# A change to a kernel

A Trainium2 kernel in raw Bass. Each change is traced through the code before it is run; then its result is given, and at the end why.

## The inputs

From the reference program:

~~~python
kernel_name = 'mk_vit_tower_d1_tok_img256_r4_f95d22'
~~~

The reference program's inputs, by name, type and shape:

~~~text
x: float32 [4, 64, 64, 64]
L0_tok_qkv_w: float32 [192, 64]
L0_tok_qkv_b: float32 [192]
L0_tok_proj_w: float32 [64, 64]
L0_tok_proj_b: float32 [64]
L0_attn_in_W: float32 [128, 64]
L0_attn_in_b: float32 [128]
L0_attn_A_W: float32 [2, 128, 128]
L0_attn_B_W: float32 [2, 128, 128]
L0_attn_B_b: float32 [2, 128]
L0_attn_C_W: float32 [2, 128, 128]
L0_attn_C_b: float32 [2, 128]
L0_attn_D_W: float32 [2, 128, 128]
L0_attn_D_b: float32 [2, 128]
L0_attn_ln_w: float32 [2, 128]
L0_attn_ln_b: float32 [2, 128]
L0_attn_out_W: float32 [64, 128]
L0_attn_out_b: float32 [64]
L0_ffn_route_id: int32 [64]
L0_ffn_Wi: float32 [128, 64]
L0_ffn_bi: float32 [128]
L0_ffn_Wr: float32 [2, 16, 128, 128]
L0_ffn_br: float32 [2, 16, 128]
L0_ffn_Ws: float32 [2, 1, 128, 128]
L0_ffn_bs: float32 [2, 1, 128]
L0_ffn_Wo: float32 [64, 128]
L0_ffn_bo: float32 [64]
~~~

## The kernel

This version passes the check below. Parts that the changes do not touch are left out, as marked.

~~~python
import numpy as np
import concourse.bass as bass
from concourse import mybir
from contextlib import ExitStack
class Names:
    pass
BATCH, ROWS, COLS, FEAT = 4, 64, 64, 64
HALF = 2
BROWS = (BATCH // HALF) * ROWS
WIN = 8
NPOS = WIN * WIN
HEADS, HD = 8, 8
PAIRS = (BROWS // WIN) * (COLS // WIN)
TILES = BROWS // WIN
PPT = PAIRS // TILES
HID = 128
LAYERS = 2
EXPERTS = 16
# ... lines 19 to 21 left out
SEGS = 64
# ... lines 23 to 25 left out
NT = 512
C_IDENT, C_CENT64, C_MEAN64, C_CENT128, C_MEAN128 = (128 * n for n in range(5))
C_STACK = 640
# ... lines 29 to 32 left out
def shape_constants():
# ... lines 34 to 44 left out
    half = HD // 2
# ... lines 46 to 58 left out
 W_D0, W_D1, W_S0, W_S1) = range(20)
NW = 20
(V_BQ, V_BK, V_BV, V_PROJ, V_IN, V_BB0, V_BB1, V_CB0, V_CB1, V_DB0, V_DB1, V_LW0, V_LW1, V_LB0, V_LB1,
 V_OUT, V_FI, V_BO, V_BS0, V_BS1, V_BR) = range(21)
NV = V_BR + LAYERS * EXPERTS
(D_PROJ, D_C0, D_C1, D_B1, D_OUT) = range(5)
def at_least(eng, sem, count):
    if isinstance(count, int) and count <= 0:
        return
    eng.wait_ge(sem, count)
# ... lines 69 to 78 left out
def stand_apart(eng, sem):
    eng.sem_inc(sem, 1)
def program(nc, a, out):
    F32, I32 = mybir.dt.float32, mybir.dt.int32
    ctx = ExitStack()
    with ctx:
        def sb(name, shape, dt=F32):
            return ctx.enter_context(nc.sbuf_tensor(name, shape, dt))
        def sem(name):
            return ctx.enter_context(nc.semaphore(name))
        m = Names()
        m.nc, m.a, m.out, m.sem, m.F32, m.I32 = nc, a, out, sem, F32, I32
        m.ALU, m.ACT, m.AX = mybir.AluOpType, mybir.ActivationFunctionType, mybir.AxisListType
        m.apart = sem("apart")
        m.const = sb("const", [128, C_END])
        m.wt = sb("wt", [128, NW, 128])
        m.experts = sb("experts", [128, LAYERS, EXPERTS + 1, HID + 1])
        m.route = sb("route", [1, SEGS], I32)
        m.entry = sb("entry", [128, BATCH, ROWS + 1])
        m.vec = sb("vec", [128, 64])
        m.dvec = sb("dvec", [128, 12])
        m.eps = sb("eps", [128, 1])
        m.h = sb("h", [128, BROWS, COLS])
        m.big1 = sb("big1", [128, CHUNKS * COLS])
        m.big2 = sb("big2", [128, CHUNKS * COLS])
        m.bank = [ctx.enter_context(nc.psum_tensor(f"bank{n}", [128, NT], F32)) for n in range(8)]
        m.agree = sb("agree", [128, 1])
        m.ones = sb("ones", [128, 1])
        m.flag = sb("flag", [1, 1], I32)
        m.ring = sb("ring", [128, 2, NT])
        m.warm = m.ring[:, 0, :].rearrange("p (k n) -> p k n", n=CHUNKS)
        m.gap = m.ring[:, 1, 0:CHUNKS]
        m.mean_r = sb("mean_r", [128, 2, 128], mybir.dt.float32r)
        m.halves = sb("halves", [128, 2, 2, NT], mybir.dt.float32r)
# ... lines 113 to 216 stand in the diff
            pool.memset(m.ones[:, :], 1.0)
# ... lines 218 to 259 stand in the diff
            dve.memset(B.v_aug[:, :, :, :, :], 0.0).then_inc(zeroed, 1)
            dve.wait_ge(zeroed, 3)
            v_heads = B.v_aug.rearrange("p a b (c k) d -> p (a b) c k d", k=2)
            for k in range(2):
                dve.memset(v_heads[64 * k:64 * k + 64, :, :, k, HD], 1.0)
# ... lines 265 to 280 stand in the diff
            dve.tensor_scalar(valid2, route_f, float(EXPERTS), None, ALU.is_lt).then_inc(route, 1)
            dve.wait_ge(route, 3)
            dve.tensor_tensor(valid, valid, valid2, ALU.mult).then_inc(route, 1)
            dve.wait_ge(route, 4)
            dve.scalar_tensor_tensor(route_f, route_f, -float(EXPERTS), valid, ALU.add, ALU.mult).then_inc(route, 1)
            dve.wait_ge(route, 5)
            dve.tensor_scalar(m.route[:, :], route_f, float(EXPERTS), None, ALU.add)
            dve.wait_ge(small_out, 1)
            dve.wait_ge(weights, NGW)
            for l in range(LAYERS):
                shared = m.vec[:, V_BS0 + l:V_BS0 + l + 1]
                dve.tensor_scalar(m.experts[:, l, 0:EXPERTS, HID:HID + 1],
                                  m.vec[:, V_BR + l * EXPERTS:V_BR + (l + 1) * EXPERTS].unsqueeze(2),
# ... lines 294 to 307 stand in the diff
    sums = {D_PROJ: [(ident, v(V_PROJ)), (w(W_PROJ), v(V_BV))],
            D_C0: [(cent, v(V_CB0)), (cent, v(V_DB0))],
# ... lines 310 to 321 stand in the diff
        v = m.big2[:, cur[0]:cur[0] + n]
        cur[0] += n
        assert cur[0] <= CHUNKS * COLS
        if len(shape) == 1:
            return v
        names = "abcde"[:len(shape)]
        return v.rearrange("p (" + " ".join(names) + ") -> p " + " ".join(names),
                           **{c: s for c, s in zip(names, shape)})
    B.x_now = buf(2, PPT, 2, NPOS)
    B.rot = buf(4, NT)
    B.q_bd = buf(2, PPT, 128)
    B.k_rot = buf(2, PPT, NPOS)
    B.k_mask = buf(4, HEADS, NPOS)
    B.shifted = buf(2, HEADS, NPOS)
    B.probs = buf(2, NT)
    B.probs_t = buf(2, 4, 128)
    B.v_aug = buf(2, PPT * HALF, HEADS, HD + 1)
    B.top = buf(2, HEADS)
    B.inv = buf(4, HEADS)
    B.o_bd = buf(PPT, 128)
    B.o_t = buf(NT)
    return B
def window_attention(m, B):
    nc, sem, ALU, ACT, AX = m.nc, m.sem, m.ALU, m.ACT, m.AX
    x_now, rot, q_bd, k_rot, k_mask, shifted = B.x_now, B.rot, B.q_bd, B.k_rot, B.k_mask, B.shifted
    probs, probs_t, v_aug, top, inv, o_bd, o_t = B.probs, B.probs_t, B.v_aug, B.top, B.inv, B.o_bd, B.o_t
    b_s, b_pt, b_o, b_h = m.bank[0:2], m.bank[2:4], m.bank[4:6], m.bank[7]
# ... lines 349 to 359 stand in the diff
    S.swapped, S.sin_done, S.cos_done = (sem("at_" + n) for n in ("swapped", "sin_done", "cos_done"))
    S.q_ready, S.krot, S.kmask, S.scores, S.maxed = (sem("at_" + n) for n in ("q_ready", "krot", "kmask", "scores", "maxed"))
    S.shifted, S.probs, S.pt, S.pt_copied, S.av = (sem("at_" + n) for n in ("shifted", "probs", "pt", "pt_copied", "av"))
    S.inv, S.normed, S.ot, S.ot_copied, S.proj = (sem("at_" + n) for n in ("inv", "normed", "ot", "ot_copied", "proj"))
    S.h, = (sem("at_" + n) for n in ("h",))
    def over_tiles(eng, tile):
# ... lines 366 to 368 left out
        with eng.Fori(1, (TILES - 2) // 2) as u:
            tile(u * 2 + 1, 1, "mid")
            tile(u * 2 + 2, 0, "mid")
        tile(TILES - 1, (TILES - 1) % 2, "last")
        tile(TILES, TILES % 2, "drain")
    def flags(kind):
        return kind != "drain", kind in ("first", "mid"), kind != "first"
# ... lines 376 to 385 stand in the diff
                    elif n < 3:
                        at_least(pe, S.copied, t * 2 + n)
                    else:
                        at_least(pe, S.v_copied, t * 4 + 2)
                if n < 2:
                    pe.matmul(b_x[:, :], m.wt[:, (W_Q, W_K)[n], :], x_now[:, par, :, 0, :],
                              start=True, stop=True).then_inc(S.x_mm, 1)
                else:
                    for k in range(4):
                        pr = 4 * (n - 2) + k
                        tok = x_now[:, par, pr, :, :].rearrange("p a n -> p (a n)")
                        last = pe.matmul(b_x[:, 128 * k:128 * k + 128], tok, m.wt[:, W_V, :], start=True, stop=True)
                    last.then_inc(S.x_mm, 1)
# ... lines 399 to 403 left out
            def turn_experts(groups):
                for g in groups:
                    l, e = fours[g]
                    if g < 3:
                        pe.wait_ge(*((S.shifted, PAIRS) if g < 2 else (S.v_copied, 4 * TILES)))
                    else:
                        pe.wait_ge(S.added, g - 2)
                    pe.wait_ge(experts_in[l], 16)
                    for n in range(4):
                        last = pe.transpose(b_e[g % 3][:, 128 * n:128 * n + 128], m.experts[:, l, e + n, 0:HID],
                                            cst(C_IDENT, 128))
                    last.then_inc(S.turned, 1)
            def tile(t, par, kind):
                now, nxt, prev = flags(kind)
                for j in range(PPT):
# ... lines 419 to 426 left out
                    if prev and j == 4:
                        at_least(pe, S.normed, t * 8)
                        at_least(pe, S.h, t - 1)
                        for pr in range(PPT):
                            last = pe.matmul(b_h[:, NPOS * pr:NPOS * (pr + 1)], o_bd[:, pr, :], cst(C_STACK, NPOS),
                                             start=True, stop=True)
                        last.then_inc(S.ot, 1)
                    if (now and j >= 1) or (prev and j < 1):
                        at_least(pe, S.probs, i)
                        at_least(pe, S.pt_copied, i - 2)
                        for c in range(4):
                            last = pe.transpose(b_pt[(j + 1) % 2][:, 128 * c:128 * c + 128],
                                                probs[:, (j + 1) % 2, 128 * c:128 * c + 128], cst(C_IDENT, 128))
                        last.then_inc(S.pt, 1)
                    if (now and j >= 2) or (prev and j < 2):
# ... lines 442 to 448 left out
                        dst = bo_psum[(jj % 4) // 2][:, jj % 2, 0:144].rearrange("p (h k d) -> p h k d", h=HALF, k=4)
                        for c in range(4):
                            last = pe.matmul(dst[:, :, c, :], probs_t[:, j % 2, c, :],
                                             v_aug[:, vpar, HALF * jj:HALF * jj + 2, 2 * c:2 * c + 2, :]
                                             .rearrange("p a h d -> p a (h d)"), start=True, stop=True)
                        last.then_inc(S.av, 1)
# ... lines 455 to 462 stand in the diff
            scores(0, 0, 0)
# ... lines 464 to 469 stand in the diff
                dve.stream_shuffle(rot[:, 2 * n + 1, :], rot[:, 2 * n, :], [f ^ 1 for f in range(32)])\
                    .then_inc(S.swapped, 1)
                dve.wait_ge(S.swapped, t * 2 + n + 1)
                term = rot[:, 2 * n + 1, :].rearrange("p (w n) -> p w n", n=NPOS)
                dve.tensor_tensor(term, term, table((C_SINQ, C_SINK)[n]), ALU.mult).then_inc(S.sin_done, 1)
            def tile(t, par, kind):
                now, nxt, prev = flags(kind)
                for j in range(PPT):
                    i = t * PPT + j
                    if now:
# ... lines 480 to 485 left out
                        dve.tensor_tensor(shifted[:, j % 2], sc, top[:, j % 2, :].unsqueeze(2)
                                          .broadcast_to([128, HEADS, NPOS]), ALU.subtract).then_inc(S.shifted, 1)
                    if (now and j in (4, 6)) or (prev and j in (0, 2)):
# ... lines 489 to 496 left out
                        for p, (s, c) in enumerate(halves):
                            dve.reciprocal(inv[s, 2 * b:2 * b + 2, :], outs[p][:, :, :, HD]).then_inc(S.inv, 1)
                        for p, (s, c) in enumerate(halves):
                            dve.wait_ge(S.inv, n0 + 1 + p)
                            dve.tensor_tensor(
                                o_bd[s, jj:jj + 2, 64 * p:64 * p + 64].rearrange("p n (h d) -> p n h d", d=HD),
# ... lines 503 to 522 stand in the diff
                at_least(act, S.krot if n else S.q_ready, t if n else t * 2)
                act.activation(rot[:, 2 * n, :], b_x[:, :], ACT.Identity, bias=m.vec[:, V_BQ + n:V_BQ + n + 1])\
                    .then_inc(S.copied, 1)
            def v_copy(t, par, n):
                at_least(act, S.x_mm, t * 4 + 3 + n)
                b_x = first_banks[2 + n] if isinstance(t, int) and t == 0 else m.bank[6]
                at_least(act, S.av, t * PPT - PPT)
                src = b_x[:, :].rearrange("p (a c k d) -> p a c k d", a=8, c=4, k=2)
                dst = v_aug[:, par, 8 * n:8 * n + 8, :, :].rearrange("p a (c k) d -> p a c k d", k=2)
                for k in range(2):
                    s = slice(64 * k, 64 * k + 64)
                    act.activation(dst[s, :, :, k, 0:HD], src[s, :, :, k, :], ACT.Copy).then_inc(S.v_copied, 1)
            def tile(t, par, kind):
                now, nxt, prev = flags(kind)
                for j in range(PPT):
# ... lines 538 to 543 left out
                    if (now and j >= 1) or (prev and j < 1):
                        at_least(act, S.pt, i)
# ... lines 546 to 553 stand in the diff
                        at_least(act, S.ot, t)
                        at_least(act, S.proj, t - 1)
                        act.activation(o_t, b_h[:, :], ACT.Copy).then_inc(S.ot_copied, 1)
                    if prev and j == 7:
                        at_least(act, S.proj, t)
# ... lines 559 to 564 stand in the diff
                v_copy(0, 0, n)
            over_tiles(act, tile)
        @block.gpsimd
        def _(pool):
            def mask(i, par, jj):
                at_least(pool, S.scores, i - 3)
                pool.tensor_tensor(k_mask[:, jj % 4], k_rot[:, par, jj, :].unsqueeze(1).broadcast_to([128, HEADS, NPOS]),
# ... lines 572 to 577 left out
            def add_q(t, par):
# ... lines 579 to 582 left out
                for p in range(HALF):
                    s = slice(64 * p, 64 * p + 64)
                    at_least(pool, S.q_ready, t * 2 + p)
                    pool.tensor_tensor(q_bd[s, par, :, 64 * p:64 * p + 64],
                                       rot[s, 0, :].rearrange("p (w n) -> p w n", n=NPOS),
                                       rot[s, 1, :].rearrange("p (w n) -> p w n", n=NPOS), ALU.add).then_inc(S.q_ready, 1)
                at_least(pool, S.q_ready, t * 2 + 2)
            def add_k(t, par):
# ... lines 591 to 593 left out
                pool.tensor_tensor(k_rot[:, par].rearrange("p w n -> p (w n)"), rot[:, 2, :], rot[:, 3, :],
                                   ALU.add).then_inc(S.krot, 1)
                pool.wait_ge(S.krot, t + 1)
            def tile(t, par, kind):
                now, nxt, prev = flags(kind)
                for j in range(PPT):
# ... lines 600 to 608 left out
                    elif nxt:
                        mask(i + 3, 1 - par, j + 3 - PPT)
# ... lines 611 to 614 left out
            for jj in range(3):
                mask(jj, 0, jj)
# ... lines 617 to 629 stand in the diff
    for n in range(2):
        last = pe.matmul(bank, m.mean_r[:, which, :], m.halves[:, n, slot, :], start=(n == 0), stop=(n == 1))
    return last
def norm_and_project(m, kind):
    sem, ALU, ACT = m.sem, m.ALU, m.ACT
    m.x1 = m.big1[:, :].rearrange("p (c n) -> p c n", n=CHUNKS)
    m.y = m.big2[:, CHUNKS * COLS - BROWS * COLS:]
# ... lines 637 to 640 left out
    N.centred, N.squared, N.variance, N.log, N.rstd = (sem(f"{kind}_" + n) for n in ("centred", "squared", "variance", "log", "rstd"))
    N.scaled, N.product, N.copied0, N.copied1 = (sem(f"{kind}_" + n) for n in ("scaled", "product", "copied0", "copied1"))
    N.summed, N.added, N.rounded, N.rest = (sem(f"{kind}_" + n) for n in ("summed", "added", "rounded", "rest"))
    b_c, b_v, b_x = m.bank[0:4], m.bank[4:6], m.bank[6:8]
    w = lambda c: m.const[:, c:c + 128]
    project, add = kind == "in", kind == "ffn"
    def over_tiles(eng, slot):
        over_slots(eng, TILES, slot, 3 if add else 2, 1 if project else 0)
    with m.nc.Block() as block:
        @block.tensor
        def _(pe):
            def out_product(t, q):
                at_least(pe, N.added, t - 1)
                for p in range(HALF):
                    last = pe.matmul(b_x[q % 2][:, :], m.wt[:, W_OUT0 + p, :],
                                     m.x1[:, :, bass.ds(t * WIN + p * BROWS, WIN)],
                                     start=(p == 0), stop=(p == HALF - 1))
                last.then_inc(N.summed, 1)
# ... lines 659 to 668 left out
            def in_product(t, q):
# ... lines 670 to 672 left out
                for p in range(HALF):
                    half = slice(64 * p, 64 * p + 64)
                    pe.matmul(b_x[p][:, :], m.wt[half, W_IN, :], u[half, q % 2, :], start=True, stop=True)\
                        .then_inc(N.product, 1)
            def slot(s, q):
# ... lines 678 to 690 left out
        def _(act):
            def slot(s, q):
# ... lines 693 to 702 left out
                if project and within(s - 1, TILES):
                    at_least(act, N.product, s * 2 - 1)
                    dst, src = copy_in(s - 1, 0)
                    act.activation(dst, src, ACT.Identity, bias=m.vec[:, V_IN:V_IN + 1]).then_inc(N.copied0, 1)
# ... lines 707 to 709 left out
        def _(dve):
            def slot(s, q):
# ... lines 712 to 719 left out
                if within(s, TILES):
# ... lines 721 to 723 left out
                    dst = u[:, q % 2, :] if project else m.y[:, bass.ds(s * NT, NT)]
                    dve.tensor_tensor(dst, b_c[q][:, :], rstd[:, q % 2, :], ALU.mult).then_inc(N.scaled, 1)
# ... lines 726 to 730 left out
                if project and within(s - 1, TILES):
                    at_least(dve, N.product, s * 2)
                    dst, src = copy_in(s - 1, 1)
                    dve.tensor_scalar(dst, src, m.vec[:, V_IN:V_IN + 1], None, ALU.add).then_inc(N.copied1, 1)
            over_tiles(dve, slot)
def recurrence(m, layer):
    sem, ALU, ACT = m.sem, m.ALU, m.ACT
    x1 = m.x1
    hs = m.hs = m.big2[:, :].rearrange("p (c n) -> p c n", n=CHUNKS)
    GROUPS, GB = 2, BATCH // 2
    GC = CHUNKS // GROUPS
# ... lines 742 to 744 left out
    bank = [[m.bank[2 * g + k][:, 0:GC] for k in range(2)] for g in range(GROUPS)]
# ... lines 746 to 755 left out
    MAIN = COLS + 1
    with m.nc.Block() as block:
        @block.vector
        def _(dve):
            dve.memset(warm[1], 0.0).then_inc(cleared, 1)
            for g in range(GROUPS):
                dve.wait_ge(stepped[g], WARM + MAIN)
                dve.tensor_tensor(by_row(m.gap[:, cols[g]]), by_row(hs[:, COLS - 1, cols[g]]), ending[g],
                                  ALU.subtract).then_inc(compared, 1)
            dve.wait_ge(compared, GROUPS)
            dve.tensor_tensor(m.gap, m.gap, m.gap, ALU.mult).then_inc(compared, 1)
            dve.wait_ge(compared, GROUPS + 1)
            dve.tensor_scalar(m.gap, m.gap, TOL * TOL, None, ALU.is_le).then_inc(compared, 1)
            dve.wait_ge(compared, GROUPS + 2)
            dve.tensor_reduce(m.agree[:, :], m.gap.rearrange("p (b r) -> p b r", r=ROWS)[:, :, 0:ROWS - 1],
                              m.AX.XY, ALU.min).then_inc(compared, 1)
            dve.wait_ge(counted, 1)
            dve.tensor_copy(m.flag[:, :], m.bank[7][0:1, 0:1])
# ... lines 774 to 803 left out
        def _(pe):
# ... lines 805 to 823 left out
        def _(act):
            act.preload_act_table(ACT.Tanh)
            with act.Fori(0, WARM // 2) as u:
                for k in range(2):
                    for g in range(GROUPS):
                        act.wait_ge(summed[g], u * 2 + (k + 1))
                        act.activation(warm[k][:, cols[g]], bank[g][k], ACT.Tanh, bias=bias).then_inc(stepped[g], 1)
            for g in range(GROUPS):
                act.wait_ge(stepped[g], WARM)
                act.activation(ending[g], by_row(warm[1][:, cols[g]]), ACT.Copy).then_inc(stepped[g], 1)
            main_states(act, summed, stepped, WARM)
    with m.nc.Block() as block:
        @block.tensor
        def _(pe):
            agreeing = pe.value_load(m.flag[0:1, 0:1], min_val=0, max_val=128)
            with pe.If(agreeing < 128):
                with pe.Fori(0, ROWS - 1) as rep:
                    for g in range(GROUPS):
                        at = rep * MAIN + 1
                        pe.wait_ge(again_stepped[g], at)
                        step_b(pe, g, 0, 0)
                    main_pass(pe, again_summed, again_stepped, rep * MAIN)
        @block.scalar
        def _(act):
            agreeing = act.value_load(m.flag[0:1, 0:1], min_val=0, max_val=128)
            with act.If(agreeing < 128):
                with act.Fori(0, ROWS - 1) as rep:
                    for g in range(GROUPS):
                        act.activation(ending[g], by_row(hs[:, COLS - 1, cols[g]]), ACT.Copy)\
                            .then_inc(again_stepped[g], 1)
                    main_states(act, again_summed, again_stepped, rep * COLS)
                    for g in range(GROUPS):
                        act.wait_ge(again_stepped[g], rep * MAIN + MAIN)
def mix_and_norm(m, layer):
    sem, ALU, ACT = m.sem, m.ALU, m.ACT
# ... lines 859 to 872 left out
        def _(pe):
            def slot(s, q):
                if within(s, STEPS):
                    at_least(pe, M.rest, s + 1)
                    at_least(pe, M.log, s - 1)
                    mean_product(m, pe, b_v[q % 2][:, :], 1, q % 2).then_inc(M.variance, 1)
                if within(s + 2, STEPS):
                    y = b_y[(q + 2) % 4][:, :]
                    at_least(pe, M.written, s - 1)
                    pe.matmul(y, w_c, hs[:, bass.ds((s + 2) * NT, NT)], start=True, stop=False)
                    pe.matmul(y, w_d, x[:, bass.ds((s + 2) * NT, NT)], start=False, stop=True).then_inc(M.mixed, 1)
            over_tiles(pe, slot)
        @block.scalar
        def _(act):
            def slot(s, q):
                if within(s, STEPS):
                    at_least(act, M.variance, s + 1)
                    at_least(act, M.written, s - 1)
                    act.activation(rstd[q % 2], b_v[q % 2][:, :], ACT.Ln, bias=m.eps[:, :]).then_inc(M.log, 1)
                    act.wait_ge(M.log, s + 1)
                    act.activation(rstd[q % 2], rstd[q % 2], ACT.Exp, scale=-0.5).then_inc(M.rstd, 1)
                if within(s + 2, STEPS):
                    at_least(act, M.mixed, s + 3)
                    at_least(act, M.rest, s + 1)
                    act.activation(square[:, q % 2, :], b_y[(q + 2) % 4][:, :], ACT.Square, bias=bias).then_inc(M.squared, 1)
            act.preload_act_table_set("natural_log_exp_and_others")
            over_tiles(act, slot)
        @block.vector
        def _(dve):
            def slot(s, q):
                if within(s + 1, STEPS):
                    at_least(dve, M.squared, s + 2)
                    at_least(dve, M.variance, s)
                    q1 = (q + 1) % 2
                    dve.tensor_copy(m.halves[:, 0, q1, :], square[:, q1, :]).then_inc(M.rounded, 1)
                    at_least(dve, M.rounded, s + 2)
                    dve.tensor_tensor(m.halves[:, 1, q1, :], square[:, q1, :], m.halves[:, 0, q1, :].bitcast(m.F32),
                                      ALU.subtract).then_inc(M.rest, 1)
                if within(s, STEPS):
                    at_least(dve, M.rstd, s + 1)
                    dve.scalar_tensor_tensor(x[:, bass.ds(s * NT, NT)], b_y[q][:, :], bias, rstd[q % 2],
                                             ALU.add, ALU.mult).then_inc(M.written, 1)
            over_tiles(dve, slot)
def routed_ffn(m):
    sem, ALU, ACT = m.sem, m.ALU, m.ACT
# ... lines 918 to 926 left out
    RING = 4
# ... lines 928 to 937 left out
    R.final, R.turned, R.result = (sem("ffn_" + n) for n in ("final", "turned", "result"))
# ... lines 939 to 989 left out
        def _(act):
            def unit(t, q):
                par = q % 2
                u = t * 2 + par
                if runs(u, 0):
                    at_least(act, R.mm1, u + 1)
                    at_least(act, R.mm2, u - 1)
                    act.activation(act1[:, par, :], b1[par][:, :], ACT.Relu, bias=m.vec[:, V_FI:V_FI + 1]).then_inc(R.relu1, 1)
                if runs(u, 1):
                    at_least(act, R.mm2, u)
                    at_least(act, R.mm3, u - 2)
                    for s in range(2):
                        c = slice(SEG * s, SEG * s + SEG)
                        last = act.activation(act2[:, 1 - par, c], b2[1 - par][:, c], ACT.Relu,
                                              bias=expert[:, 0, (q - 1) % RING, s, HID:HID + 1])
                    last.then_inc(R.relu2, 1)
            over_units(act, unit)
# ... lines 1007 to 1033 left out
        def _(pool):
            def unit(t, q):
                par = q % 2
                u = t * 2 + par
                if runs(u, 0):
                    at_least(pool, R.relu3, u - RING + 1)
                    if not isinstance(u, int):
                        stand_apart(pool, m.apart)
                    for s in range(2):
                        e = pool.value_load(m.route[0:1, bass.ds(t * 2 + (par * SEGS // 2 + s), 1)],
                                            min_val=0, max_val=EXPERTS)
                        pool.tensor_copy(expert[:, :, q, s, :],
                                         m.experts[:, :, bass.ds(e, 1), :].rearrange("p l a c -> p l (a c)"))\
                            .then_inc(R.expert, 1)
            over_units(pool, unit)
        @block.sync
        def _(sp):
            def unit(t, q):
                if q % 2 == 1 and runs(t * 2 + 1, 5):
                    slot = q // 2
                    at_least(sp, R.result, t - 1)
                    stand_apart(sp, m.apart)
                    for p in range(HALF):
                        sp.dma_start(out[bass.ds((t - 2) * NT + p * BROWS * COLS, NT), :]
                                     .rearrange("(i s) f -> i (s f)", s=4), result[:, slot, p]).then_inc(stored[slot], 16)
            over_units(sp, unit)
            for slot in range(2):
                sp.wait_ge(stored[slot], TILES * 16)
# ... lines 1062 to 1081 left out
~~~

## The check

Each version is built for the chip and then run in the instruction-level simulator with its race detector on. The run must end, and the outputs must be finite and agree with the reference within bounds. A version can fail by a data race, a semaphore race, a deadlock, NaN or inf, wrong values, a read of memory that it has not written, or a refusal by the build. The simulator fills memory that was never written with NaN and refuses most reads of bytes that still belong to an earlier tile.

## Change 1, to the kernel above

~~~diff
--- before.py
+++ after.py
@@ -113,104 +113,39 @@
         buffers = attention_buffers(m)
         prepare(m, buffers)
         window_attention(m, buffers)
+        fold_weights(m)
         norm_and_project(m, "in")
         for layer in range(LAYERS):
             recurrence(m, layer)
             mix_and_norm(m, layer)
         norm_and_project(m, "ffn")
         routed_ffn(m)
+def row_of(vector):
+    return vector.rearrange("(a n) -> a n", a=1)
 def prepare(m, B):
-    a, sem, ALU, ACT = m.a, m.sem, m.ALU, m.ACT
-    rows = m.ring[0:64, 0, 0:128]
-    x_tok = m.big1[:, 0:HALF * COLS * FEAT].rearrange("p (c h f) -> p c h f", h=HALF, f=FEAT)
-    m.x_t = m.big1[:, HALF * COLS * FEAT:2 * HALF * COLS * FEAT].rearrange("p (w n) -> p w n", n=NPOS)
+    a, sem, ALU = m.a, m.sem, m.ALU
+    m.rows = m.ring[0:64, 0, 0:128]
     ident = m.const[:, C_IDENT:C_IDENT + 128]
-    m.route_raw = m.ring[0:1, 1, 0:SEGS].bitcast(m.I32)
     zeroed, const_in, attn_in, vec_in = (sem(n) for n in ("zeroed", "const_in", "attn_in", "vec_in"))
     turned, taken, small, small_out = (sem(n) for n in ("turned", "taken", "small", "small_out"))
-    flipped, by_dve, by_act, m.rest_in = (sem(n) for n in ("flipped", "flip_dve", "flip_act", "rest_in"))
-    XCH = 8
-    x_in = [sem(f"x_in{n}") for n in range(XCH)]
-    NG = COLS // 4
-    n_attn, n_vec, n_rest = [0], [0], [0]
-    weights, route = sem("weights"), sem("route")
     m.x_ready = [sem(f"at_x_ready{n}") for n in range(2)]
-    route_f, valid, valid2 = (m.ring[0:1, 1, SEGS * n:SEGS * (n + 1)] for n in (1, 2, 3))
-    jobs = [(m.wt[:, n, :], ident, False) for n in range(W_FIN0, W_C0)]
-    jobs += [(m.wt[:, n, :], m.const[:, C_CENT128:C_CENT128 + 128], n >= W_D0) for n in range(W_C0, W_S0)]
-    jobs += [(m.wt[:, n, :], ident, True) for n in (W_S0, W_S1)]
-    NGW = len(jobs) // 4
-    def load(eng, slot, src, rows_at=0, cols_at=0, into=None):
-        n, c = src.shape
-        dst = m.wt[rows_at:rows_at + n, slot, cols_at:cols_at + c]
-        if slot <= W_PROJ:
-            eng.dma_start(dst, src).then_inc(attn_in, 16)
-            n_attn[0] += 16
-        else:
-            eng.dma_start(dst, src).then_inc(m.rest_in, 16)
-            n_rest[0] += 16
-    def flip_dest(g):
-        wc, j0 = (4 * g) // WIN, (4 * g) % WIN
-        v = m.x_t.rearrange("p (t w) (i j) -> p w j t i", w=WIN, j=WIN)
-        return v[:, wc, j0:j0 + 4, :, :]
-    def flip_src(g):
-        return m.bank[4 + g % 4][:, :].rearrange("p (j t i) -> p j t i", j=4, i=WIN)
     with m.nc.Block() as block:
         @block.sync
         def _(sp):
+            for t in range(2):
+                load_x(m, B, sp, t, t)
             sp.wait_ge(zeroed, 2)
             for p in range(HALF):
-                for n, slot in enumerate((W_Q, W_K, W_V)):
-                    load(sp, slot, a["L0_tok_qkv_w"][64 * n:64 * n + 64, :], 64 * p, 64 * p)
-                load(sp, W_PROJ, a["L0_tok_proj_w"], 64 * p, 64 * p)
-            def vector(row, src, at=0):
-                c = src.shape[1]
-                sp.dma_start(rows[row:row + src.shape[0], at:at + c], src).then_inc(vec_in, 16)
-                n_vec[0] += 16
-            for p in range(HALF):
-                for n, row in enumerate((V_BQ, V_BK, V_BV)):
-                    vector(row, a["L0_tok_qkv_b"][64 * n:64 * n + 64].rearrange("(a n) -> a n", a=1), 64 * p)
-                vector(V_PROJ, a["L0_tok_proj_b"].rearrange("(a n) -> a n", a=1), 64 * p)
-                vector(V_OUT, a["L0_attn_out_b"].rearrange("(a n) -> a n", a=1), 64 * p)
-                vector(V_BO, a["L0_ffn_bo"].rearrange("(a n) -> a n", a=1), 64 * p)
-            for row, name in ((V_IN, "L0_attn_in_b"), (V_FI, "L0_ffn_bi")):
-                vector(row, a[name].rearrange("(a n) -> a n", a=1))
-            for row, name in ((V_BB0, "B_b"), (V_CB0, "C_b"), (V_DB0, "D_b"), (V_LW0, "ln_w"), (V_LB0, "ln_b")):
-                vector(row, a["L0_attn_" + name])
-            vector(V_BS0, a["L0_ffn_bs"].rearrange("l s h -> (l s) h"))
-            vector(V_BR, a["L0_ffn_br"].rearrange("l e h -> (l e) h"))
-            for p in range(HALF):
-                load(sp, W_IN, a["L0_attn_in_W"], 0, 64 * p)
-                load(sp, W_FIN0 + p, a["L0_ffn_Wi"], 0, 64 * p)
-                load(sp, W_OUT0 + p, a["L0_attn_out_W"], 64 * p, 0)
-            load(sp, W_FOUT, a["L0_ffn_Wo"])
-            for l in range(LAYERS):
-                for slot, name in ((W_A0, "A_W"), (W_B0, "B_W"), (W_C0, "C_W"), (W_D0, "D_W")):
-                    load(sp, slot + l, a["L0_attn_" + name][l])
-                load(sp, W_S0 + l, a["L0_ffn_Ws"][l, 0])
-            sp.dma_start(m.route_raw, a["L0_ffn_route_id"].rearrange("(a n) -> a n", a=1)).then_inc(m.rest_in, 16)
-            n_rest[0] += 16
-            sp.wait_ge(by_dve, 2 * NG)
-            sp.wait_ge(by_act, 2 * NG)
-            for t in range(2):
-                load_x(m, B, sp, t, t)
+                half = slice(64 * p, 64 * p + 64)
+                sp.dma_start(m.wt[half, W_Q:W_V + 1, half], a["L0_tok_qkv_w"].rearrange("(n r) c -> r n c", n=3))\
+                    .then_inc(attn_in, 16)
+                sp.dma_start(m.wt[half, W_PROJ, half], a["L0_tok_proj_w"]).then_inc(attn_in, 16)
+                sp.dma_start(m.rows[V_BQ:V_BV + 1, half], a["L0_tok_qkv_b"].rearrange("(n c) -> n c", n=3))\
+                    .then_inc(vec_in, 16)
+                sp.dma_start(m.rows[V_PROJ:V_PROJ + 1, half], row_of(a["L0_tok_proj_b"])).then_inc(vec_in, 16)
         @block.scalar
         def _(act):
             act.dma_start(m.const[:, :], a["consts"]).then_inc(const_in, 16)
-            for n in range(XCH):
-                for p in range(HALF):
-                    c = slice(COLS // XCH * n, COLS // XCH * (n + 1))
-                    act.dma_start(x_tok[:, c, p, :], a["x"][2 * p:2 * p + 2, :, c, :].rearrange("b r c f -> (b r) c f"))\
-                        .then_inc(x_in[n], 16)
-            for g in range(1, NG, 2):
-                act.wait_ge(flipped, g + 1)
-                for j in range(4):
-                    act.activation(flip_dest(g)[:, j], flip_src(g)[:, j], ACT.Copy).then_inc(by_act, 1)
-            for g in range(NGW):
-                act.wait_ge(turned, g + 2)
-                at = W_FIN0 + 4 * g
-                act.activation(m.wt[:, at:at + 4, :].rearrange("p n c -> p (n c)"), m.bank[4 + g][:, :], ACT.Copy)\
-                    .then_inc(weights, 1)
         @block.gpsimd
         def _(pool):
             pool.memset(m.eps[:, :], EPS)
@@ -218,42 +153,19 @@
         @block.tensor
         def _(pe):
             pe.wait_ge(const_in, 16)
-            for g in range(NG):
-                if g % (NG // XCH) == 0:
-                    pe.wait_ge(x_in[g // (NG // XCH)], 16 * HALF)
-                if g >= 4:
-                    pe.wait_ge(by_dve if g % 2 == 0 else by_act, 4 * ((g - 4) // 2 + 1))
-                for n in range(4):
-                    last = pe.transpose(m.bank[4 + g % 4][:, 128 * n:128 * n + 128],
-                                        x_tok[:, 4 * g + n, :, :].rearrange("p h f -> p (h f)"), ident)
-                last.then_inc(flipped, 1)
-            pe.wait_ge(attn_in, n_attn[0])
-            for n, (w, mv) in enumerate(((W_Q, ident), (W_K, ident), (W_V, ident), (W_PROJ, ident))):
-                last = pe.matmul(m.bank[0][:, 128 * n:128 * n + 128], m.wt[:, w, :], mv, start=True, stop=True)
+            pe.wait_ge(attn_in, 16 * 2 * HALF)
+            for n, w in enumerate((W_Q, W_K, W_V, W_PROJ)):
+                last = pe.transpose(m.bank[0][:, 128 * n:128 * n + 128], m.wt[:, w, :], ident)
             last.then_inc(turned, 1)
-            pe.wait_ge(vec_in, n_vec[0])
-            pe.matmul(m.bank[2][:, 0:64], rows, ident[0:64, 0:64], start=True, stop=True).then_inc(small, 1)
-            pe.wait_ge(m.rest_in, n_rest[0])
-            pe.wait_ge(by_dve, 2 * NG)
-            pe.wait_ge(by_act, 2 * NG)
-            for g in range(NGW):
-                for n, (w, mv, plus) in enumerate(jobs[4 * g:4 * g + 4]):
-                    dst = m.bank[4 + g][:, 128 * n:128 * n + 128]
-                    if mv is ident and not plus:
-                        last = pe.transpose(dst, w, ident)
-                        continue
-                    last = pe.matmul(dst, w, mv, start=True, stop=not plus)
-                    if plus:
-                        last = pe.matmul(dst, ident, mv, start=False, stop=True)
-                last.then_inc(turned, 1)
+            pe.wait_ge(vec_in, 16 * 2 * HALF)
+            pe.matmul(m.bank[2][:, 0:64], m.rows, ident[0:64, 0:64], start=True, stop=True).then_inc(small, 1)
             pe.wait_ge(taken, 1)
             pe.wait_ge(small_out, 1)
-            pe.wait_ge(weights, NGW)
-            product_sums(m, pe, m.bank[3]).then_inc(small, 1)
+            product_sums(m, pe, m.bank[3], (D_PROJ,)).then_inc(small, 1)
         @block.vector
         def _(dve):
             dve.memset(m.wt[:, 0:W_IN, :], 0.0).then_inc(zeroed, 1)
-            dve.memset(rows, 0.0).then_inc(zeroed, 1)
+            dve.memset(m.rows, 0.0).then_inc(zeroed, 1)
             dve.memset(m.entry[:, :, 0:1], 0.0)
             dve.memset(B.q_bd[:, :, :, :], 0.0)
             dve.memset(B.o_bd[:, :, :], 0.0)
@@ -265,16 +177,80 @@
             dve.wait_ge(const_in, 16)
             for n, c in enumerate((C_MEAN64, C_MEAN128)):
                 dve.tensor_copy(m.mean_r[:, n, :], m.const[:, c:c + 128])
-            for g in range(0, NG, 2):
-                dve.wait_ge(flipped, g + 1)
-                for j in range(4):
-                    dve.tensor_copy(flip_dest(g)[:, j], flip_src(g)[:, j]).then_inc(by_dve, 1)
             dve.wait_ge(turned, 1)
-            quad = lambda b, n: b[:, 0:128 * n].rearrange("p (n c) -> p n c", c=128)
-            dve.tensor_copy(m.wt[:, W_Q:W_PROJ + 1, :], quad(m.bank[0], 4)).then_inc(taken, 1)
+            dve.tensor_copy(m.wt[:, W_Q:W_PROJ + 1, :].rearrange("p n c -> p (n c)"), m.bank[0][:, :]).then_inc(taken, 1)
             dve.wait_ge(small, 1)
             dve.tensor_copy(m.vec[:, :], m.bank[2][:, 0:64]).then_inc(small_out, 1)
-            dve.wait_ge(m.rest_in, n_rest[0])
+            dve.wait_ge(small, 2)
+            dve.tensor_copy(m.dvec[:, D_PROJ:D_PROJ + 1], m.bank[3][:, D_PROJ:D_PROJ + 1])
+def load_x(m, B, sp, t, par):
+    for p in range(HALF):
+        src = m.a["x"][2 * p:2 * p + 2].rearrange("b r c f -> (b r c) f")[bass.ds(t * NT, NT), :]
+        sp.dma_start(B.x_tok[:, par, :, p, :], src.rearrange("(n q) f -> q n f", q=128)).then_inc(m.x_ready[par], 16)
+def load_rest(m, sp):
+    a = m.a
+    m.rest_in, m.n_rest = m.sem("rest_in"), 0
+    m.route_raw = m.ring[0:1, 1, 0:SEGS].bitcast(m.I32)
+    def load(dst, src):
+        sp.dma_start(dst, src).then_inc(m.rest_in, 16)
+        m.n_rest += 16
+    for p in range(HALF):
+        half = slice(64 * p, 64 * p + 64)
+        load(m.rows[V_OUT:V_OUT + 1, half], row_of(a["L0_attn_out_b"]))
+        load(m.rows[V_BO:V_BO + 1, half], row_of(a["L0_ffn_bo"]))
+        load(m.wt[:, W_IN, half], a["L0_attn_in_W"])
+        load(m.wt[:, W_FIN0 + p, half], a["L0_ffn_Wi"])
+        load(m.wt[half, W_OUT0 + p, :], a["L0_attn_out_W"])
+    load(m.wt[0:FEAT, W_FOUT, :], a["L0_ffn_Wo"])
+    for slot, name in ((W_A0, "A_W"), (W_B0, "B_W"), (W_C0, "C_W"), (W_D0, "D_W")):
+        load(m.wt[:, slot:slot + LAYERS, :], a["L0_attn_" + name].rearrange("l h d -> h l d"))
+    load(m.wt[:, W_S0:W_S0 + LAYERS, :], a["L0_ffn_Ws"].rearrange("l s h d -> h (l s) d"))
+    for row, name in ((V_IN, "L0_attn_in_b"), (V_FI, "L0_ffn_bi")):
+        load(m.rows[row:row + 1, :], row_of(a[name]))
+    for row, name in ((V_BB0, "B_b"), (V_CB0, "C_b"), (V_DB0, "D_b"), (V_LW0, "ln_w"), (V_LB0, "ln_b")):
+        load(m.rows[row:row + LAYERS, :], a["L0_attn_" + name])
+    load(m.rows[V_BS0:V_BS0 + LAYERS, :], a["L0_ffn_bs"].rearrange("l s h -> (l s) h"))
+    load(m.rows[V_BR:V_BR + LAYERS * EXPERTS, :], a["L0_ffn_br"].rearrange("l e h -> (l e) h"))
+    load(m.route_raw, row_of(a["L0_ffn_route_id"]))
+def fold_weights(m):
+    sem, ALU, ACT = m.sem, m.ALU, m.ACT
+    ident, cent = (m.const[:, c:c + 128] for c in (C_IDENT, C_CENT128))
+    turned, weights, small, small_out, route = (sem("rest_" + n) for n in ("turned", "weights", "small", "small_out", "route"))
+    route_f, valid, valid2 = (m.ring[0:1, 1, SEGS * n:SEGS * (n + 1)] for n in (1, 2, 3))
+    jobs = [(m.wt[:, n, :], ident, False) for n in range(W_FIN0, W_C0)]
+    jobs += [(m.wt[:, n, :], cent, n >= W_D0) for n in range(W_C0, W_S0)]
+    jobs += [(m.wt[:, n, :], ident, True) for n in (W_S0, W_S1)]
+    NGW = len(jobs) // 4
+    with m.nc.Block() as block:
+        @block.tensor
+        def _(pe):
+            pe.wait_ge(m.rest_in, m.n_rest)
+            pe.matmul(m.bank[NGW][:, 0:64], m.rows, ident[0:64, 0:64], start=True, stop=True).then_inc(small, 1)
+            for g in range(NGW):
+                for n, (w, mv, plus) in enumerate(jobs[4 * g:4 * g + 4]):
+                    dst = m.bank[g][:, 128 * n:128 * n + 128]
+                    if mv is ident and not plus:
+                        last = pe.transpose(dst, w, ident)
+                        continue
+                    last = pe.matmul(dst, w, mv, start=True, stop=not plus)
+                    if plus:
+                        last = pe.matmul(dst, ident, mv, start=False, stop=True)
+                last.then_inc(turned, 1)
+            pe.wait_ge(small_out, 1)
+            pe.wait_ge(weights, NGW)
+            product_sums(m, pe, m.bank[NGW + 1], (D_C0, D_C1, D_B1, D_OUT)).then_inc(small, 1)
+        @block.scalar
+        def _(act):
+            for g in range(NGW):
+                act.wait_ge(turned, g + 1)
+                at = W_FIN0 + 4 * g
+                act.activation(m.wt[:, at:at + 4, :].rearrange("p n c -> p (n c)"), m.bank[g][:, :], ACT.Copy)\
+                    .then_inc(weights, 1)
+        @block.vector
+        def _(dve):
+            dve.wait_ge(small, 1)
+            dve.tensor_copy(m.vec[:, :], m.bank[NGW][:, 0:64]).then_inc(small_out, 1)
+            dve.wait_ge(m.rest_in, m.n_rest)
             dve.tensor_copy(route_f, m.route_raw).then_inc(route, 1)
             dve.wait_ge(route, 1)
             dve.tensor_scalar(valid, route_f, 0.0, None, ALU.is_ge).then_inc(route, 1)
@@ -294,14 +270,14 @@
                                   shared, None, ALU.add)
                 dve.tensor_copy(m.experts[:, l, EXPERTS, HID:HID + 1], shared)
                 dve.tensor_copy(m.experts[:, l, EXPERTS, 0:HID], m.wt[:, W_S0 + l, :])
+                of_layer = m.experts[:, l, 0:EXPERTS, 0:HID]
+                dve.tensor_tensor(of_layer, of_layer, m.wt[:, W_S0 + l, :].unsqueeze(1)
+                                  .broadcast_to([128, EXPERTS, 128]), ALU.add)
             dve.wait_ge(small, 2)
-            dve.tensor_copy(m.dvec[:, D_PROJ:D_OUT + 1], m.bank[3][:, D_PROJ:D_OUT + 1])
+            dve.tensor_copy(m.dvec[:, D_C0:D_OUT + 1], m.bank[NGW + 1][:, D_C0:D_OUT + 1])
             for slot, scale in ((W_B1, V_LW0), (W_D1, V_LW0), (W_OUT0, V_LW1), (W_OUT1, V_LW1)):
                 dve.tensor_scalar(m.wt[:, slot, :], m.wt[:, slot, :], m.vec[:, scale:scale + 1], None, ALU.mult)
-def load_x(m, B, sp, t, par):
-    for k in range(2):
-        sp.dma_start(B.x_now[:, par, :, k, :], m.x_t[:, bass.ds(t * PPT, PPT), :]).then_inc(m.x_ready[par], 16)
-def product_sums(m, pe, bank):
+def product_sums(m, pe, bank, which):
     ident, cent = (m.const[:, c:c + 128] for c in (C_IDENT, C_CENT128))
     v = lambda n: m.vec[:, n:n + 1]
     w = lambda n: m.wt[:, n, :]
@@ -310,12 +286,13 @@
             D_C1: [(cent, v(V_CB1)), (cent, v(V_DB1)), (w(W_D1), v(V_LB0))],
             D_B1: [(ident, v(V_BB1)), (w(W_B1), v(V_LB0))],
             D_OUT: [(ident, v(V_OUT)), (w(W_OUT0), v(V_LB1)), (w(W_OUT1), v(V_LB1))]}
-    for d, terms in sums.items():
-        for k, (x, y) in enumerate(terms):
-            last = pe.matmul(bank[:, d:d + 1], x, y, start=(k == 0), stop=(k == len(terms) - 1))
+    for d in which:
+        for k, (x, y) in enumerate(sums[d]):
+            last = pe.matmul(bank[:, d:d + 1], x, y, start=(k == 0), stop=(k == len(sums[d]) - 1))
     return last
 def attention_buffers(m):
     B = Names()
+    B.x_tok = m.big1[:, 0:2 * NT].rearrange("p (s n h f) -> p s n h f", s=2, h=HALF, f=FEAT)
     cur = [0]
     def buf(*shape):
         n = int(np.prod(shape))
@@ -349,11 +326,14 @@
     first_banks = (m.bank[6], b_s[0], b_o[1], b_h)
     bo_psum = [b[:, :].rearrange("p (n s) -> p n s", s=256) for b in b_o]
     cst = lambda c, n: m.const[:, c:c + n]
+    x_source = b_h[:, :].rearrange("p (i w j) -> p w i j", w=PPT, j=WIN)
+    x_place = lambda par, k: x_now[:, par, :, k, :].rearrange("p w (i j) -> p w i j", j=WIN)
     table = lambda c: cst(c, NPOS).unsqueeze(1).broadcast_to([128, PPT, NPOS])
     x_ready = m.x_ready
     experts_in = [sem(f"experts_in{l}") for l in range(LAYERS)]
     S = Names()
     S.turned, S.added = sem("at_experts_turned"), sem("at_experts_added")
+    S.x_turned, S.x_placed, S.x_placed_too = (sem("at_" + n) for n in ("x_turned", "x_placed", "x_placed_too"))
     b_e = (*b_s, m.bank[6])
     fours = [(l, e) for l in range(LAYERS) for e in range(0, EXPERTS, 4)]
     S.x_mm, S.copied, S.v_copied = (sem("at_" + n) for n in ("x_mm", "copied", "v_copied"))
@@ -376,10 +356,21 @@
     with nc.Block() as block:
         @block.tensor
         def _(pe):
+            def turn_x(t, par):
+                at_least(pe, x_ready[par], (t - par) * 16 + 32)
+                if isinstance(t, int) and t == 1:
+                    pe.wait_ge(S.v_copied, 4)
+                at_least(pe, S.h, t - 2)
+                for n in range(4):
+                    last = pe.transpose(b_h[:, 128 * n:128 * n + 128],
+                                        B.x_tok[:, par, n, :, :].rearrange("p h f -> p (h f)"), cst(C_IDENT, 128))
+                last.then_inc(S.x_turned, 1)
             def product(t, par, n):
                 first = isinstance(t, int) and t == 0
                 b_x = first_banks[n] if first else m.bank[6]
-                at_least(pe, x_ready[par], (t - par) * 16 + 32)
+                if n == 0:
+                    at_least(pe, S.x_placed, t + 1)
+                    at_least(pe, S.x_placed_too, t + 1)
                 if not first:
                     if n == 0:
                         at_least(pe, S.v_copied, t * 4)
@@ -455,8 +446,11 @@
                     if prev and j == 6:
                         at_least(pe, S.ot_copied, t)
                         pe.matmul(b_h[:, :], m.wt[:, W_PROJ, :], o_t, start=True, stop=True).then_inc(S.proj, 1)
-                    if nxt and j in (0, 2, 4, 5):
-                        product(t + 1, 1 - par, (0, 2, 4, 5).index(j))
+                    if nxt and j == 0:
+                        turn_x(t + 1, 1 - par)
+                    if nxt and j in (1, 2, 4, 5):
+                        product(t + 1, 1 - par, (1, 2, 4, 5).index(j))
+            turn_x(0, 0)
             for n in range(4):
                 product(0, 0, n)
             at_least(pe, S.q_ready, 2)
@@ -464,6 +458,9 @@
             over_tiles(pe, tile)
         @block.vector
         def _(dve):
+            def place_x(t, par):
+                dve.wait_ge(S.x_turned, t + 1)
+                dve.tensor_copy(x_place(par, 0), x_source).then_inc(S.x_placed, 1)
             def sin_term(t, n):
                 dve.wait_ge(S.copied, t * 2 + n + 1)
                 stand_apart(dve, m.apart)
@@ -503,20 +500,24 @@
                                 outs[p][:, :, :, 0:HD],
                                 inv[s, 2 * b:2 * b + 2, :].unsqueeze(3).broadcast_to([64, 2, HEADS, HD]),
                                 ALU.mult).then_inc(S.normed, 1)
-                    if nxt and j in (1, 3):
-                        sin_term(t + 1, j // 2)
+                    if nxt and j == 0:
+                        place_x(t + 1, 1 - par)
+                    if nxt and j in (2, 3):
+                        sin_term(t + 1, j - 2)
                     if kind == "drain" and j == 3:
                         for g, (l, e) in enumerate(fours):
                             dve.wait_ge(S.turned, g + 1)
-                            dve.tensor_tensor(m.experts[:, l, e:e + 4, 0:HID],
-                                              b_e[g % 3][:, :].rearrange("p (n c) -> p n c", c=128),
-                                              m.wt[:, W_S0 + l, :].unsqueeze(1).broadcast_to([128, 4, 128]),
-                                              ALU.add).then_inc(S.added, 1)
+                            dve.tensor_copy(m.experts[:, l, e:e + 4, 0:HID],
+                                            b_e[g % 3][:, :].rearrange("p (n c) -> p n c", c=128)).then_inc(S.added, 1)
+            place_x(0, 0)
             for n in range(2):
                 sin_term(0, n)
             over_tiles(dve, tile)
         @block.scalar
         def _(act):
+            def place_x(t, par):
+                act.wait_ge(S.x_turned, t + 1)
+                act.activation(x_place(par, 1), x_source, ACT.Copy).then_inc(S.x_placed_too, 1)
             def qk_copy(t, n):
                 b_x = first_banks[n] if isinstance(t, int) and t == 0 else m.bank[6]
                 at_least(act, S.x_mm, t * 4 + 1 + n)
@@ -546,8 +547,10 @@
                         at_least(act, S.av, i - 2)
                         act.activation(probs_t[:, (j + 1) % 2].rearrange("p c n -> p (c n)"),
                                        b_pt[(j + 1) % 2][:, :], ACT.Copy).then_inc(S.pt_copied, 1)
-                    if nxt and j in (0, 2):
-                        qk_copy(t + 1, j // 2)
+                    if nxt and j == 0:
+                        place_x(t + 1, 1 - par)
+                    if nxt and j in (1, 2):
+                        qk_copy(t + 1, j - 1)
                     if nxt and j in (4, 5):
                         v_copy(t + 1, 1 - par, j - 4)
                     if prev and j == 5:
@@ -559,6 +562,7 @@
                         act.activation(m.h[:, bass.ds(t * WIN - WIN, WIN), :].rearrange("p i (w j) -> p w i j", j=WIN),
                                        b_h[:, :].rearrange("p (w i j) -> p w i j", w=WIN, j=WIN),
                                        ACT.Identity, bias=m.dvec[:, D_PROJ:D_PROJ + 1]).then_inc(S.h, 1)
+            place_x(0, 0)
             for n in range(2):
                 qk_copy(0, n)
             for n in range(2):
@@ -617,13 +621,14 @@
             over_tiles(pool, tile)
         @block.sync
         def _(sp):
+            load_rest(m, sp)
             for l in range(LAYERS):
                 sp.dma_start(m.experts[:, l, 0:EXPERTS, 0:HID], m.a["L0_ffn_Wr"][l].rearrange("e h d -> h e d"))\
                     .then_inc(experts_in[l], 16)
             with sp.Fori(1, TILES // 2) as k:
                 for par in range(2):
                     t = k * 2 + par
-                    sp.wait_ge(S.x_mm, t * 4 - 4)
+                    sp.wait_ge(S.x_turned, t - 1)
                     stand_apart(sp, m.apart)
                     load_x(m, B, sp, t, par)
 def mean_product(m, pe, bank, which, slot):
~~~

### Trace

1. Hunks in order.
 - `program`: `fold_weights(m)` is called after `window_attention`.
 - `prepare`: whole-image load and flip, `flipped`, `by_dve`, `by_act`, `weights`, `route` and the late weights go. Two `load_x` calls come first, with merged weight and bias DMAs. `attn_in` and `vec_in` are now awaited at 64.
 - `load_x`: writes raw tokens to `B.x_tok` in `big1`. `load_rest` issues the late DMAs on `m.rest_in`. `fold_weights` uses banks 0 to 5.
 - `product_sums`: takes `which`.
 - Attention: `turn_x` on PE into `b_h` (bank 7); `place_x` on DVE and ACT; semaphores `x_turned`, `x_placed`, `x_placed_too`. Products move to j 1, 2, 4, 5, sin terms to 2, 3, q/k copies to 1, 2. Expert bias add moves to `fold_weights`. SP waits on `S.x_turned`.

2. Are the prepare counts right? Each p issues two `attn_in` DMAs and two `vec_in` DMAs, so each semaphore ends at 4 × 16 = 64, equal to `16 * 2 * HALF`. DMAs into `wt` and `rows` follow `sp.wait_ge(zeroed, 2)`. The destination `m.wt[half, W_Q:W_V + 1, half]` is [64,3,64] and the source "(n r) c -> r n c" is [64,3,64]. PE transposes four slots to bank 0, DVE copies 512 columns and raises `taken`. `small` goes 1, then 2, with `small_out` between. The D_PROJ sum needs only V_PROJ, V_BV and W_PROJ, all loaded. These counts agree.

3. What went with the removed waits? The rest weights are no longer read in prepare. In attention the only late-weight reader was the W_S0 add, now a plain `tensor_copy`. Their first reader is `fold_weights`, whose PE begins with `pe.wait_ge(m.rest_in, m.n_rest)`. The loads count 10 + 1 + 4 + 1 + 2 + 5 + 2 + 1 = 26, giving 416, and `n_rest` is summed by the same function before `fold_weights` is traced.

4. Layout of the new x path. `x_tok` takes 1024 columns: 2 × 4 × 2 × 64. For tile t, 512 tokens are i*64 + c, read as token = n*128 + q. Transpose n puts partition (h f), column 128n + q, in `b_h`, so the column is i*64 + w*8 + j. `x_source` reads "(i w j) -> w i j" and `x_place` writes w, (i j). The window order in `x_now` results, with k = 0 from DVE and k = 1 from ACT. Both are three-free-dimension fp32 patterns reading PSUM and writing SBUF, allowed for both engines.

5. Is `x_tok` refilled too early? Tile 0 leaves `x_ready[0]` at 32, tile 1 leaves `x_ready[1]` at 32. SP at t=2 waits `x_turned` 1, so slot 0 has been read; at t=8 it waits 7, meaning tiles 0 to 6 are turned; at t=15 it waits 14. PE waits (t − par)*16 + 32: t=2 gives 64, t=15 gives 256 = 8 × 32. Refills of one parity start only after the previous full count was seen, so partial DMA increments cannot satisfy a wait wrongly. Nothing else printed in this phase uses `big1`.

6. Is bank 7 safe between PE writers? At start, `turn_x(0,0)`, then product 0 waits for `x_placed` 1 and `x_placed_too` 1 before product 3 overwrites `b_h`. `turn_x(1)` waits `v_copied` 4, which comes after both V copies. In tile t=5, `turn_x(6)` waits `S.h` 4, so h of tile 3 is out of `b_h`. At j=1 product(6) waits both placed counts at 7, before the output matmul at j=4. At tile 14 the turn is tile 15 with `S.h` 13; the last and drain tiles make no turn. Each PE overwrite has its reader's wait.

7. Does `x_now` get overwritten while read? place_x(t+1) runs in tile t and replaces tile t−1's data. Its products were issued in tile t−2. The Trainium skill, on TensorE, states matmuls start and complete in program order, so `x_turned` at t+2 follows them. That answers the reuse.

8. Can the moved pieces deadlock? DVE and ACT at j=0 wait for PE's turn at the end of PE j=0; that needs `S.h` t−1, raised by ACT in the preceding tile's j=7. PE j=1 waits the placements. ACT j=1 copies Q after product 0, DVE j=2 consumes it; ACT j=2 copies K after product 1, DVE j=3 consumes it. PE j=4 needs copied 2(t+1)+2 from ACT j=2. Products and copies keep index order. The Pool lines for the add positions are left out; the printed chain has no backward edge.

9. Do DVE and ACT collide in bank 7? Both place_x calls wait the same `x_turned` value and may read `b_h` at once. The Trainium skill's PSUM page says a ScalarE read and a VectorE read on one bank × quadrant raise `PSUM_COLLISION` on silicon. No semaphore separates the two. On the chip this is a hazard; as a memory dependency it is two reads of unchanged bytes, with no write between. Whether the check's detector counts read against read is not shown, so the question stays open as the main risk.

10. `fold_weights` order. Is NGW whole? `prepare` zeroes 0:W_IN and FIN and OUT need their unused halves zero, so FIN0 follows PROJ: slots 4 to 19, 16 jobs, NGW = 4. Banks 0 to 3 hold groups, 4 the vectors, 5 the sums. ACT writes a group's slots after its `turned`; DVE reads W_S after `weights` 4; sums run after `small_out` 1 and `weights` 4; the scaling of W_B1 and others follows `small` 2. The expert add reads `experts` from the earlier Block and writes 0:HID in place. `dvec` column 0 keeps D_PROJ; columns 1 to 4 come from bank 5. `vec` is rebuilt from `rows`, whose attention entries are still present. Same values as before.

11. Weighing. Layout, counts, reuse and ordering all follow through. The riskiest new access is the pair of `b_h` reads: the lines waiting `x_placed` and `x_placed_too` before PE overwrites close the write side, but nothing closes the read-against-read side. The forecast is a pass, with a bank conflict in `place_x` as the chief alternative.

Verdict before the run: it passes the check (chance of passing: 62 in 100).

### Result

The version failed with a data race.

~~~text
PsumBankConflict: PSUM bank conflict (core 0): Activation READ(bank7) and the earlier DVE READ(bank7) both use PSUM bank 7, partitions 0-31, and nothing orders them: the earlier instruction is DVE instruction #14 and engine Activation is only synchronized with DVE instructions through #13.
Prior Instruction I-1188 : DVE TensorCopy wait:S[at_x_turned]>=1 out=[dt.float32@big2_set:[[16384, 128], [128, 8], [1, 64]]] in=[dt.float32@bank7_set:[[512, 128], [8, 8], [64, 8], [1, 8]]]  update:S[at_x_placed]++1
Current Instruction I-1812 : ACT Activation wait:S[at_x_turned]>=1 out=[dt.float32@big2_set+64:[[16384, 128], [128, 8], [1, 64]]] in=[dt.float32@bank7_set:[[512, 128], [8, 8], [64, 8], [1, 8]], 0, 1, 0] func=ActivationFunctionType.Copy  update:S[at_x_placed_too]++1
~~~

## Trying a fix

Step 9 found this fault: I-1188, the DVE copy, and I-1812, the ACT copy, both wait only for `at_x_turned` 1 and read bank 7. ACT must also wait for DVE's `x_placed`; the later PE overwrites already wait for both placements.

~~~diff
--- before.py
+++ after.py
@@ -518,4 +518,5 @@
             def place_x(t, par):
                 act.wait_ge(S.x_turned, t + 1)
+                act.wait_ge(S.x_placed, t + 1)
                 act.activation(x_place(par, 1), x_source, ACT.Copy).then_inc(S.x_placed_too, 1)
             def qk_copy(t, n):
~~~

`x_placed` t + 1 is raised when DVE's read of `b_h` completes, so ACT's read follows it in the opening call and in every tile. The new risk is a cycle: DVE's work at j = 0 would have to need a later ACT result. The printed DVE work there needs earlier scores and `av` only, so none is expected. Left-out lines and a second hidden race are the remaining doubts; a pass is more likely. Chance of passing: 80 in 100.

The patched version passed the check.

The run confirms that ordering ACT's read of `b_h` after DVE's removes the message and that no deadlock or second fault follows in the simulator; the patched version was not run on a chip. The added wait cures the fault. It gives up the overlap of the two `place_x` copies. The try's "needs earlier scores and `av` only" was wrong: at j = 0 DVE's `place_x` also waits for `x_turned`, which PE raises after `S.h` t − 1, a result that ACT gives in the preceding tile and so before its own new wait. The waits in DVE's left-out lines are not printed, so only the run bears out that no cycle forms there. `act.wait_ge(S.x_turned, t + 1)` stays in front of it, though DVE raises `x_placed` only after the same wait.

## Why change 1 failed

The rule that decides the case: two engines' accesses to the same 32-partition quadrant of one PSUM bank need an order, reads included. The message applies it, and the Trainium skill's PSUM page gives it for a chip.

The kernel before the change had no `place_x`. Its flips gave even `g` to DVE and odd `g` to ACT, in different banks of `4 + g % 4`.

A chip would likely be harmed too (not run): that page measured ScalarE-read with VectorE-read on one bank × quadrant raising `PSUM_COLLISION`, with wrong data for the colliding readers.

The trace in hindsight. Step 9 found the pair and wrote "No semaphore separates the two", then left it open with "Whether the check's detector counts read against read is not shown". That was the error. The check lists a data race among its failures, and the PSUM page cited in that step already counts reads against reads. Calling it "two reads of unchanged bytes" applied the ordinary memory rule to a bank, where two engines need an order even if neither writes.

Step 11 then forecast a pass while stating that nothing closed that side.

Step 6 tested only PE's overwrites of bank 7, which are indeed covered; the patched version needed no change there. The recounts in steps 2, 3 and 5 (64, 416 and 256) hold. In step 10 the remark that zeroed halves put FIN0 after PROJ is loose reasoning for slot 4. Step 1 misnames what left attention: "Expert bias add" is the addition of the weights `m.wt[:, W_S0 + l, :]`, which step 3 names rightly as the W_S0 add.

To carry over. When a change lets ScalarE and VectorE read the same quadrant of one PSUM bank after one common wait, require an ordering between the two reads, or have one read the other's SBUF copy after a wait for that copy; that neither writes does not make them safe.
